# Ordering on the Activation engine between the early edge products and the second-pass node stages that share a PSUM bank

A Trainium2 kernel in raw Bass, reviewed for correctness before it was run.

## The reference

~~~python
import numpy as np
import jax
import jax.numpy as jnp
def _softmax(x, axis=-1):
    return jax.nn.softmax(x, axis=axis)
def _gelu(x):
    return jax.nn.gelu(x, approximate=True)
def _silu(x):
    return jax.nn.silu(x)
def _sigmoid(x):
    return jax.nn.sigmoid(x)
def _layernorm(x, axis=-1, eps=1e-05):
    m = jnp.mean(x, axis=axis, keepdims=True)
    v = jnp.var(x, axis=axis, keepdims=True)
    return (x - m) / jnp.sqrt(v + eps)
def _scatter_add(tgt, idx, src, axis=0):
    return tgt.at[idx].add(src)
def _segment_sum(src, seg, n):
    return jax.ops.segment_sum(src, seg, n)
kernel_name = 'mk_gnn_resnorm_d2_gnn_r8_8e4340'
def setup_inputs(seed: int=0):
    np.random.seed(seed)
    _w = jnp.asarray
    def _rec_inputs():
        import jax
        import jax.numpy as jnp
        _gk = jax.random.key(seed)
        x = -0.0003713 + 1 * jax.random.normal(jax.random.fold_in(_gk, 1), (6250, 256), jnp.float32)
        _s = jax.random.randint(jax.random.fold_in(_gk, 2), (50000,), 0, 6250, jnp.int32)
        _d = jax.random.randint(jax.random.fold_in(_gk, 3), (50000,), 0, 6250, jnp.int32)
        _loop = jnp.arange(6250, dtype=jnp.int32)
        src = jnp.concatenate([_s, _d, _loop])
        dst = jnp.concatenate([_d, _s, _loop])
        _o = jnp.argsort(dst, stable=True)
        src = src[_o]
        dst = dst[_o]
        edge_attr_256 = 5.93493e-05 + 1.00006 * jax.random.normal(jax.random.fold_in(_gk, 11), (106250, 256), jnp.float32)
        return (x, src, dst, edge_attr_256)
    x, src, dst, edge_attr_256 = _rec_inputs()
    def _L0_gnn_setup():
        import jax, jax.numpy as jnp
        import numpy as np
        N, E, D = (6250, 37500, 256)
        BN_EPS = 1e-05
        def _bn(z, gamma, beta, mean, var):
            return (z - mean) * jax.lax.rsqrt(var + BN_EPS) * gamma + beta
        key = jax.random.key(seed)
        ks = jax.random.split(key, 8)
        s = 1.0 / np.sqrt(D)
        return {'x': jax.random.normal(ks[0], (N, D), dtype=jnp.float32), 'edge_index': jax.random.randint(ks[1], (2, E), 0, N, dtype=jnp.int64), 'edge_attr': jax.random.normal(ks[2], (E, D), dtype=jnp.float32), 'W1': jax.random.normal(ks[3], (D, D), dtype=jnp.float32) * s, 'b1': jnp.zeros((D,), jnp.float32), 'W2': jax.random.normal(ks[4], (D, D), dtype=jnp.float32) * s, 'b2': jnp.zeros((D,), jnp.float32), 'bn1_gamma': jnp.ones((D,), jnp.float32), 'bn1_beta': jnp.zeros((D,), jnp.float32), 'bn1_mean': jnp.zeros((D,), jnp.float32), 'bn1_var': jnp.ones((D,), jnp.float32), 'bn2_gamma': jnp.ones((D,), jnp.float32), 'bn2_beta': jnp.zeros((D,), jnp.float32), 'bn2_mean': jnp.zeros((D,), jnp.float32), 'bn2_var': jnp.ones((D,), jnp.float32)}
    _L0_gnn_all = _L0_gnn_setup()
    _L0_gnn_in = {k: v for k, v in _L0_gnn_all.items() if k in ('W1', 'b1', 'W2', 'b2', 'bn1_gamma', 'bn1_beta', 'bn1_mean', 'bn1_var', 'bn2_gamma', 'bn2_beta', 'bn2_mean', 'bn2_var')}
    del _L0_gnn_all
    def _L1_gnn_setup():
        import jax, jax.numpy as jnp
        import numpy as np
        N, E, D = (2500, 40000, 256)
        EPS = 1e-05
        def _layer_norm(x, gamma, beta):
            mu = jnp.mean(x, axis=-1, keepdims=True)
            var = jnp.mean(jnp.square(x - mu), axis=-1, keepdims=True)
            return (x - mu) * jax.lax.rsqrt(var + EPS) * gamma + beta
        key = jax.random.key(seed)
        ks = jax.random.split(key, 12)
        s = 1.0 / np.sqrt(D)
        s2 = 1.0 / np.sqrt(2 * D)
        return {'node_embeddings': jax.random.normal(ks[0], (N, D), jnp.float32), 'edge_index': jax.random.randint(ks[1], (2, E), 0, N, jnp.int64), 'edge_embeddings': jax.random.normal(ks[2], (E, D), jnp.float32), 'W1m': jax.random.uniform(ks[3], (D, D), jnp.float32, -s, s), 'b1m': jnp.zeros((D,), jnp.float32), 'W2m': jax.random.uniform(ks[4], (D, D), jnp.float32, -s, s), 'b2m': jnp.zeros((D,), jnp.float32), 'W1u': jax.random.uniform(ks[5], (D, 2 * D), jnp.float32, -s, s), 'b1u': jnp.zeros((2 * D,), jnp.float32), 'W2u': jax.random.uniform(ks[6], (2 * D, D), jnp.float32, -s2, s2), 'b2u': jnp.zeros((D,), jnp.float32), 'gamma': jnp.ones((D,), jnp.float32), 'beta': jnp.zeros((D,), jnp.float32)}
    _L1_gnn_all = _L1_gnn_setup()
    _L1_gnn_in = {k: v for k, v in _L1_gnn_all.items() if k in ('W1m', 'b1m', 'W2m', 'b2m', 'W1u', 'b1u', 'W2u', 'b2u', 'gamma', 'beta')}
    del _L1_gnn_all
    return {'x': x, 'src': src, 'dst': dst, 'edge_attr_256': edge_attr_256, 'L0_gnn_W1': _L0_gnn_in['W1'], 'L0_gnn_b1': _L0_gnn_in['b1'], 'L0_gnn_W2': _L0_gnn_in['W2'], 'L0_gnn_b2': _L0_gnn_in['b2'], 'L0_gnn_bn1_gamma': _L0_gnn_in['bn1_gamma'], 'L0_gnn_bn1_beta': _L0_gnn_in['bn1_beta'], 'L0_gnn_bn1_mean': _L0_gnn_in['bn1_mean'], 'L0_gnn_bn1_var': _L0_gnn_in['bn1_var'], 'L0_gnn_bn2_gamma': _L0_gnn_in['bn2_gamma'], 'L0_gnn_bn2_beta': _L0_gnn_in['bn2_beta'], 'L0_gnn_bn2_mean': _L0_gnn_in['bn2_mean'], 'L0_gnn_bn2_var': _L0_gnn_in['bn2_var'], 'L1_gnn_W1m': _L1_gnn_in['W1m'], 'L1_gnn_b1m': _L1_gnn_in['b1m'], 'L1_gnn_W2m': _L1_gnn_in['W2m'], 'L1_gnn_b2m': _L1_gnn_in['b2m'], 'L1_gnn_W1u': _L1_gnn_in['W1u'], 'L1_gnn_b1u': _L1_gnn_in['b1u'], 'L1_gnn_W2u': _L1_gnn_in['W2u'], 'L1_gnn_b2u': _L1_gnn_in['b2u'], 'L1_gnn_gamma': _L1_gnn_in['gamma'], 'L1_gnn_beta': _L1_gnn_in['beta']}
def reference(x, src, dst, edge_attr_256, L0_gnn_W1, L0_gnn_b1, L0_gnn_W2, L0_gnn_b2, L0_gnn_bn1_gamma, L0_gnn_bn1_beta, L0_gnn_bn1_mean, L0_gnn_bn1_var, L0_gnn_bn2_gamma, L0_gnn_bn2_beta, L0_gnn_bn2_mean, L0_gnn_bn2_var, L1_gnn_W1m, L1_gnn_b1m, L1_gnn_W2m, L1_gnn_b2m, L1_gnn_W1u, L1_gnn_b1u, L1_gnn_W2u, L1_gnn_b2u, L1_gnn_gamma, L1_gnn_beta):
    import jax
    import jax.numpy as jnp
    def _L0_gnn_ref(x, edge_index, edge_attr, W1, b1, W2, b2, bn1_gamma, bn1_beta, bn1_mean, bn1_var, bn2_gamma, bn2_beta, bn2_mean, bn2_var):
        import jax, jax.numpy as jnp
        import numpy as np
        N, E, D = (6250, 37500, 256)
        BN_EPS = 1e-05
        def _bn(z, gamma, beta, mean, var):
            return (z - mean) * jax.lax.rsqrt(var + BN_EPS) * gamma + beta
        src, dst = (edge_index[0], edge_index[1])
        msg = jax.nn.relu(x[src] + edge_attr)
        agg = jax.ops.segment_sum(msg, dst, num_segments=x.shape[0])
        conv_out = x + agg
        h = x + conv_out
        f = _bn(h, bn1_gamma, bn1_beta, bn1_mean, bn1_var)
        f = jax.nn.gelu(f @ W1.T + b1, approximate=False)
        f = f @ W2.T + b2
        return _bn(h + f, bn2_gamma, bn2_beta, bn2_mean, bn2_var)
    def _L1_gnn_ref(node_embeddings, edge_index, edge_embeddings, W1m, b1m, W2m, b2m, W1u, b1u, W2u, b2u, gamma, beta):
        import jax, jax.numpy as jnp
        import numpy as np
        N, E, D = (2500, 40000, 256)
        EPS = 1e-05
        def _layer_norm(x, gamma, beta):
            mu = jnp.mean(x, axis=-1, keepdims=True)
            var = jnp.mean(jnp.square(x - mu), axis=-1, keepdims=True)
            return (x - mu) * jax.lax.rsqrt(var + EPS) * gamma + beta
        src = edge_index[0]
        dst = edge_index[1]
        n = node_embeddings.shape[0]
        h = node_embeddings[src] + edge_embeddings
        h = jax.nn.gelu(h @ W1m + b1m, approximate=False)
        messages = h @ W2m + b2m
        agg = jax.ops.segment_sum(messages, dst, num_segments=n)
        deg = jax.ops.segment_sum(jnp.ones((dst.shape[0], 1), node_embeddings.dtype), dst, num_segments=n)
        agg = agg / jnp.maximum(deg, 1.0)
        u = jax.nn.gelu(agg @ W1u + b1u, approximate=False) @ W2u + b2u
        return _layer_norm(node_embeddings + u, gamma, beta)
    edge_index = jnp.stack([src, dst])
    x = _layernorm(x + _L0_gnn_ref(x, edge_index, edge_attr_256, L0_gnn_W1, L0_gnn_b1, L0_gnn_W2, L0_gnn_b2, L0_gnn_bn1_gamma, L0_gnn_bn1_beta, L0_gnn_bn1_mean, L0_gnn_bn1_var, L0_gnn_bn2_gamma, L0_gnn_bn2_beta, L0_gnn_bn2_mean, L0_gnn_bn2_var), axis=-1)
    x = _layernorm(x + _L1_gnn_ref(x, edge_index, edge_attr_256, L1_gnn_W1m, L1_gnn_b1m, L1_gnn_W2m, L1_gnn_b2m, L1_gnn_W1u, L1_gnn_b1u, L1_gnn_W2u, L1_gnn_b2u, L1_gnn_gamma, L1_gnn_beta), axis=-1)
    return x
_drawn_inputs = setup_inputs
def setup_inputs(seed=0):
    import zlib
    import numpy as np
    out = dict(_drawn_inputs(seed))
    spreads = {'L0_gnn_b1': (0.0, 0.8),
     'L0_gnn_b2': (0.0, 0.633),
     'L0_gnn_bn1_gamma': (1.0, 0.2),
     'L0_gnn_bn1_beta': (0.0, 0.8),
     'L0_gnn_bn1_mean': (0.0, 0.8),
     'L0_gnn_bn1_var': (1.0, 0.2),
     'L0_gnn_bn2_gamma': (1.0, 0.2),
     'L0_gnn_bn2_beta': (0.0, 0.789),
     'L0_gnn_bn2_mean': (0.0, 0.692),
     'L0_gnn_bn2_var': (1.0, 0.2),
     'L1_gnn_b1m': (0.0, 0.8),
     'L1_gnn_b2m': (0.0, 0.8),
     'L1_gnn_b1u': (0.0, 0.531),
     'L1_gnn_b2u': (0.0, 0.304),
     'L1_gnn_gamma': (1.0, 0.2),
     'L1_gnn_beta': (0.0, 0.1)}
    factors = {'L1_gnn_W1m': 4.119, 'L1_gnn_W2m': 2.903, 'L1_gnn_W1u': 2.812}
    for name, (base, spread) in spreads.items():
        noise = np.random.default_rng([zlib.crc32(name.encode()), seed]).standard_normal(out[name].shape)
        drawn = base * np.exp(spread * noise) if base else spread * noise
        out[name] = jnp.asarray(drawn.astype(out[name].dtype))
    for name, factor in factors.items():
        out[name] = (out[name] * factor).astype(out[name].dtype)
    return out
~~~

## The kernel before

This version failed with a data race:

~~~text
RaceCondition: Single-core race (core 0)
WRITE(bank3) without proper synchronization with prior op READ(bank3) which is Activation instruction #1397, but this WRITE is only synchronized with Activation instructions through #1394.
Prior Instruction I-13221 : ACT TensorCopy wait:S[early_out]>=96 out=[dt.float32@node_set+4096:[[5632, 128], [1, 512]]] in=[dt.float32@bank3_set:[[512, 128], [1, 512]]]  update:S[early_kept]++1
Current Instruction I-13236 : ACT TensorCopy wait:S[a_xab]>=54 out=[dt.float32@bank3_set:[[512, 128], [1, 242]]] in=[dt.float32@acc_set+12660:[[18990, 128], [1, 242]]]  update:S[b_over]++1
~~~

Parts that the change does not touch are left out, as marked.

~~~python
from collections import namedtuple
from contextlib import ExitStack
import numpy as np
import concourse.bass as bass
from concourse import mybir
ALU = mybir.AluOpType
ACT = mybir.ActivationFunctionType
AX_X = mybir.AxisListType.X
F32 = mybir.dt.float32
F32R = mybir.dt.float32r
I32 = mybir.dt.int32
P = 128
D = 256
KD = D // P
TILES = 8
PAIRS = TILES // 2
GROUP = TILES * P
WIN = 80
CHUNK = 242
BLK = 2
ROUND = 16
PER_ROUND = ROUND // PAIRS
ERING = 8
AHEAD = 3
ZBANKS = 4
EPS = 1e-5
OUTSIDE = -1.0e6
RSQRT_GUESS = 1597463007.0
VT = ["L0_b1", "L0_b2", "bn1_gamma", "bn1_beta", "bn1_mean", "bn1_var",
      "bn2_gamma", "bn2_beta", "bn2_mean", "bn2_var", "b2m", "b2u", "b1u_lo", "b1u_hi"]
VR = ["b1m", "gamma", "beta"]
A_AT, B_AT = 24, 30
STAGES_A = dict(xt=-10, xc=0, h=0, hx=1, z1=1, d0=1, d1=2, d2=3, g=3, z2=4, u=7, uT=8, y0=8, y1=9, st=10, dev0=11, dev1=12,
                x1=13, yr=14, xa=15, xb=16, y=16, xab=18)
STAGES_B = dict(xa=0, xb=8, over=-1, q=0, v0=3, g0=4, v1=7, g=8, w0=11, w1=12, r=13, dev0=16, dev1=17, t=20, s=21, ss=24,
                o=33, out=35)
DEV_A, DEV_B = 17, 17
ENDING = 80
NO = -10 ** 6
LAST_A = dict(
# ... lines 41 to 47 left out
LAST_B = dict(
# ... lines 49 to 53 left out
LAST_SUMS = 7
COPIES = (None, -16, -14, -11, -6, -3, 3)
TURNS = (-16, -14, -12, -8, -3, 0, 10)
ADDITIONS = (-16, -14, -12, -10, -5, -2, 2)
EARLY = 2
MADE_EARLY = tuple(range(3, 31, 4))
LAST_PAIRS = (0, 2, 4, 5)
ROOTS = ((-2, 0), (-1, 0), (-2, 1), (0, 0), (-1, 1), (1, 0), (0, 1), (1, 1))
# ... lines 62 to 82 left out
def build(nc, x, xT, src, dst, edge, edgeT, w1T, w2T, w1m, w2mT, w1u, w2u, vt, vr, out):
    N = x.shape[0]
    E = edge.shape[0]
    full = E // GROUP
    G = -(-E // GROUP)
    M = G * PAIRS
    repeated = G * GROUP - E
    NW = -(-N // WIN)
    NPAD = N + WIN
    R = N // CHUNK
    ROUNDS = R + 1
    left = N - R * CHUNK
    C = R + 2
    H2 = w1u.shape[1]
    KH = H2 // P
    TURN = 512 - (KD + 1) * WIN
# ... lines 99 to 102 left out
    LOOP_A, LOOP_B = (3, ROUNDS - 1), (4, ROUNDS - 1)
    A_END, B_END = M + max(LAST_A["degrees"]), M + max(n for places in LAST_B.values() for n in places if n is not None)
    LAST = C - 5
# ... lines 106 to 139 left out
    y_dram = nc.dram_tensor("y_scratch", [N, D], F32, kind="Internal").ap()
    xa_dram = nc.dram_tensor("xa_scratch", [N, D], F32, kind="Internal").ap()
    xb_dram = nc.dram_tensor("xb_scratch", [N, D], F32, kind="Internal").ap()
    z_early = nc.dram_tensor("z_early_scratch", [len(MADE_EARLY), P, 2 * D], F32, kind="Internal").ap()
    z_dram = nc.dram_tensor("z_scratch", [G, P, AHEAD * D], F32, kind="Internal").ap()
    with ExitStack() as ctx:
        def sb(name, shape, dt=F32):
            return ctx.enter_context(nc.sbuf_tensor(name, shape, dt))
        def sem(name):
            return ctx.enter_context(nc.semaphore(name))
        def sems(name, n):
            return [sem(f"{name}{i}") for i in range(n)]
        bank = [ctx.enter_context(nc.psum_tensor(f"bank{i}", [P, 512], F32)) for i in range(8)]
# ... lines 153 to 159 left out
        with ExitStack() as first:
            def sb_first(name, shape):
                return first.enter_context(nc.sbuf_tensor(name, shape, F32))
# ... lines 163 to 188 left out
        bmu, bmu_lo = sb("bmu", [2, H2], F32R), sb("bmu_lo", [1, H2], F32R)
        vt_sb = sb("vt_sb", [P, len(VT), KD])
        vr_sb = sb("vr_sb", [P, len(VR) + 1, D])
        bn_v, bn_r, bn_t2 = (sb(n, [P, 2 * KD]) for n in ("bn_v", "bn_r", "bn_t2"))
        bn_s, bn_c, bn_t = (sb(n, [P, 2, KD]) for n in ("bn_s", "bn_c", "bn_t"))
# ... lines 194 to 255 left out
        def row(name, rows, blocks):
            i = len(VR) if name == "b2u" else VR.index(name)
            return vr_sb[0:rows, i, :].unsqueeze(1).broadcast_to([rows, blocks, D])
        win_in, vt_in, w1m_in, consts_in = map(sem, ("win_in", "vt_in", "w1m_in", "consts_in"))
# ... lines 260 to 267 left out
        ez_in, z_out = sems("ez_in", 2), sems("z_out", 2)
        early_in, early_made, early_kept, early_out, early_summed = (
            sems("early_in", 2), sem("early_made"), sem("early_kept"), sem("early_out"), sem("early_summed"))
        z_kept0, z_kept, z_put = map(sem, ("z_kept0", "z_kept", "z_put"))
        e_moved = sem("e_moved")
# ... lines 273 to 348 left out
        def early_at(i, s):
            return [k for k, n in enumerate(MADE_EARLY) if known(i) and ROUND * i + s == n]
        early_e = [node[:, 6 + a, :].rearrange("p (k e) -> p k e", k=KD) for a in range(2)]
        early_z = node[:, 8, :]
# ... lines 353 to 357 left out
        def _(sp):
# ... lines 359 to 369 left out
            sp.dma_start(b2u_row[:], vt[:, VT.index("b2u"):VT.index("b2u") + 1, :].rearrange("p a k -> a k p"),
                         allow_slow_non_contiguous=True).then_inc(consts_in, 16)
            sp.dma_start(vr_sb[:, 0:len(VR), :], vr.partition_broadcast(P)).then_inc(consts_in, 16)
            def load_again(n, early=False):
                g, j = divmod(n, PAIRS)
                slot = n % ERING
                k = 3 * (g - G + EARLY) + j
                if early and g == G - 1 and j >= 2:
                    sp.wait_ge(early_out, 16 * len(MADE_EARLY))
                    for half in ((0, D), (D, 2 * D)) if j == 2 else ((0, 2 * D),):
                        sp.dma_start(e_all[:, slot, slice(*half)], z_early[k, :, slice(*half)]).then_inc(e_in[slot], 16)
                    return
                if j < 3 and early and k >= 0:
                    first, last = early_tiles(k)[1:]
                    sp.wait_ge(early_out, 16 * len(MADE_EARLY))
                    sp.dma_start(e_all[:, slot, (first - 2 * j) * D:(last - 2 * j) * D],
                                 z_early[k, :, (first - 2 * j) * D:(last - 2 * j) * D]).then_inc(e_in[slot], 16)
# ... lines 387 to 463 left out
            def early_columns(n):
                for k in [0, 1] * (n == 0) + [k + 2 for k, at in enumerate(MADE_EARLY[:-2]) if at + 2 == n]:
                    g, first, last = early_tiles(k)
                    if k < 2:
# ... lines 468 to 470 left out
                    sp.dma_start(early_e[k % 2][:, :, 0:(last - first) * P], edge_columns(g, first, last)
                                 ).then_inc(early_in[k % 2], 16)
                for k, at in enumerate(MADE_EARLY):
                    if at + 2 == n:
                        sp.wait_ge(early_kept, k + 1)
                        sp.dma_start(z_early[k], early_z).then_inc(early_out, 16)
            def prefill():
# ... lines 478 to 547 left out
            deviation_x(1, 0, 2, 3)
            pool.wait_ge(lists_made, 4)
            pool.wait_ge(pair_summed, M)
            pool.wait_ge(y_out, 16 * C)
            for n in range(M):
                if n == 12:
                    pool.wait_ge(xab_out, 32 * C)
                    pool.wait_ge(a_clear, C)
                if n >= ROUND:
                    pool.wait_ge(added, M + n - ROUND + 1)
                gather(y_dram, lambda g, u: src_u[:, u, g:g + 1], n, tile_of(*divmod(n, ROUND)))
            for k, (c, second) in enumerate(roots):
                if ending(c):
                    deviation_x(c - R, second, 9 if second else 6, 4 + k)
                    continue
                pool.wait_ge(last_dev[c - R + 2], 5 if second else 2)
                at = slice(BLK, 2 * BLK) if second else slice(0, BLK)
                if c == R - 2 and second:
                    pool.wait_ge(b_o, c)
                elif c == R - 2:
                    pool.wait_ge(b_dev, DEV_B * (R - 2))
                    pool.wait_ge(b_o, c - 1)
                    at = slice(0, 2 * BLK)
                deviation(small_b(c), rows, at, 4 + k)
        @block.scalar
        def _(act):
            whole = full // 16 * 16
            for i, array in enumerate((dst, src)):
                for g0, g1 in ((0, whole), (whole, full)):
                    act.dma_start(ends_i[i][g0:g1, :], array[g0 * GROUP:g1 * GROUP].rearrange("(g e) -> g e", e=GROUP)
                                  ).then_inc(ends_in[i], 16)
                act.dma_start(ends_i[i][full:G, :], array[E - GROUP:E].rearrange("(a e) -> a e", a=1)
                              ).then_inc(ends_in[i], 16)
            act.dma_start(win_i[:, 0:full], dst[0:full * GROUP].rearrange("(a g e) -> a g e", a=1, e=GROUP)[:, :, 0],
                          allow_slow_non_contiguous=True).then_inc(win_in, 16)
            act.dma_start(win_i[:, full:G], dst[E - GROUP:E - GROUP + 1].rearrange("(a b) -> a b", a=1)
                          ).then_inc(win_in, 16)
            act.wait_ge(acc_zero, 1)
            act.copy(acc[:], zero[:].unsqueeze(2).broadcast_to([P, KD + 1, NPAD])).then_inc(acc_zero, 1)
            act.wait_ge(bn_made, 1)
            act.wait_ge(general_made, 1)
            is_general = act.value_load(general[0:1, 0:1], min_val=0, max_val=1)
            def keep_weights():
                act.wait_ge(w_fused, 1)
                for k in range(KD):
                    act.copy(wmu_sb[:, k, :], bank[2 + k][:]).then_inc(w_kept, 1)
            def keep_bias():
                act.wait_ge(w_fused, 2)
                act.copy(bmu[0:1, :], bank[2][0:1, :]).then_inc(w_kept, 1)
            def node_a(i, s):
                for c in due_a("xc", i, s):
                    w, t = span(c)[1], tiles_a(c)
                    if ending(c):
                        act.wait_ge(xt_x_in, 16)
                        act.wait_ge(pair_summed, M - ROUND + (2 if c == R else 2 * PAIRS))
                    else:
                        act.wait_ge(xt_in, 16 * c + 16)
                    if later(c):
                        act.wait_ge(a_u, c)
                    for k in range(KD):
                        last = act.activation(t.xc[:, k, 0:w], t.xt[:, k, 0:w], ACT.Identity, bias=bn_c[:, 1, k:k + 1])
                    last.then_inc(a_xc, 1)
                for c in due_a("g", i, s):
                    w, t = span(c)[1], tiles_a(c)
                    act.wait_ge(a_z1, c + 1)
                    if later(c):
                        act.wait_ge(a_z2, c)
                    for k in range(KD):
                        last = act.activation(t.g[:, k, 0:w], node_bank(c, 0)[:, k * CHUNK:k * CHUNK + w], ACT.Gelu,
                                              bias=b1_f[:, k:k + 1])
                    last.then_inc(a_g, 1)
                for c in due_a("x1", i, s):
                    if ending(c):
                        continue
                    (rows, blocks), m = rows_of(c), small(c)
                    act.wait_ge(a_rs, c + 1)
                    for b in range(blocks):
                        x1 = node_bank(c, 1)[0:rows, b * D:(b + 1) * D]
                        last = act.activation(x1, x1, ACT.Identity, bias=m.nb[0:rows, b:b + 1], scale=m.rs[0:rows, b:b + 1])
                    last.then_inc(a_x1, 1)
            def node_b(i, s):
                for c in due_b("over", i, s):
                    if known(c) and c == 0:
                        act.wait_ge(a_clear, C)
                        act.wait_ge(a_xab, 2 * C)
                    else:
                        act.wait_ge(b_r, c)
                    act.copy(v_bank(c, 0)[:, 0:span(c)[1]], acc[:, KD, nodes(c)]).then_inc(b_over, 1)
                for half, (stage, made, done) in enumerate((("g0", b_v0, b_g0), ("g", b_v, b_g))):
                    for c in due_b(stage, i, s):
                        w, t = span(c)[1], tiles_b(c)
                        act.wait_ge(made, c + 1)
                        if later(c):
                            act.wait_ge(b_w, c)
                        for k in range(KD):
                            last = act.activation(t.g2[:, half, k, 0:w], v_bank(c, half)[:, k * CHUNK:k * CHUNK + w],
                                                  ACT.Gelu, bias=vec(("b1u_lo", "b1u_hi")[half], k))
                        last.then_inc(done, 1)
                for c in due_b("o", i, s):
                    (rows, blocks), t, m = rows_of(c), tiles_b(c), small_b(c)
                    act.wait_ge(b_nb, c + 1)
                    if later(c) and not apart_b(c):
                        act.wait_ge(o_out, 16 * c)
                    for b in range(blocks):
                        act_scale = m.rs[0:rows, blocks + b:blocks + b + 1]
                        last = act.activation(t.o[0:rows, b, :], t.s[0:rows, b, :], ACT.Identity,
                                              bias=m.nb[0:rows, b:b + 1], scale=act_scale)
                    last.then_inc(b_o, 1)
            def move_edges(i, s):
                act.wait_ge(e_in[s % ERING], e_used(i, s))
                if not (known(i) and ROUND * i + s < 2):
                    act.wait_ge(added, ROUND * i + s - 1)
                act.copy(e_bank(s)[:], e_all[:, s % ERING, :]).then_inc(e_moved, 1)
            def relu(i, s):
                if last_pair(i, s):
                    act.wait_ge(half_added, 1)
                    act.activation(m_sb[s][:, 0:1, :], m_sb[s][:, 0:1, :], ACT.Relu).then_inc(half_made, 1)
                    act.wait_ge(added, M)
                    act.activation(m_sb[s][:, 1:2, :], m_sb[s][:, 1:2, :], ACT.Relu).then_inc(act_made, 1)
                    return
                act.wait_ge(added, ROUND * i + s + 1)
                act.activation(m_sb[s], m_sb[s], ACT.Relu).then_inc(act_made, 1)
            def keep_two(i, q):
                act.wait_ge(pair_summed, PAIRS * (PER_ROUND * i + q) + 2)
                if not (known(i) and PER_ROUND * i + q < 2):
                    act.wait_ge(z_out[q % 2], 32 * i + 16 * (q // 2))
                act.copy(zc_sb[q % 2][:, 0:2 * D], ahead_bank[0][:]).then_inc(z_kept0, 1)
            def keep_third(i, q):
                act.wait_ge(pair_summed, PAIRS * (PER_ROUND * i + q) + PAIRS)
                act.copy(zc_sb[q % 2][:, 2 * D:3 * D], ahead_bank[1][:, 0:D]).then_inc(z_kept, 1)
            def keep_early(k):
                act.wait_ge(early_made, k + 1)
                if k:
                    act.wait_ge(early_out, 16 * k)
                act.copy(early_z, bank[3][:]).then_inc(early_kept, 1)
            def put_z(i, s, taken):
                act.wait_ge(e_in[s % ERING], e_used_again(i, s))
                if not (known(i) and ROUND * i + s < ZBANKS):
                    act.wait_ge(taken, ROUND * i + s - ZBANKS + 1)
                lo = D if s % PAIRS == 2 and not (taken is act_low and early(i, s)) else tile_of(i, s) * D
                if s % PAIRS == 2 and lo:
                    act.wait_ge(z_made, 3 * (PER_ROUND * i + s // PAIRS) + 3)
                act.copy(z_bank(s)[:, lo:2 * D], e_all[:, s % ERING, lo:2 * D]).then_inc(z_put, 1)
            def gelu(i, s):
                if last_pair(i, s):
                    act.wait_ge(pair_summed, 2 * M - ZBANKS)
                    act.wait_ge(half_added, 2)
                    act.activation(m_sb[s][:, 0:1, :], m_sb[s][:, 0:1, :], ACT.Gelu).then_inc(half_made, 1)
                    act.wait_ge(added, 2 * M)
                    act.activation(m_sb[s][:, 1:2, :], m_sb[s][:, 1:2, :], ACT.Gelu).then_inc(act_made, 1)
                    return
                act.wait_ge(added, M + ROUND * i + s + 1)
                if early(i, s) and s % PAIRS < 3:
                    act.wait_ge(early_summed, (ROUND * i + s - M) // PAIRS * 3 + 3 * EARLY + s % PAIRS + 1)
                if s % PAIRS == 3 and not (known(i) and ROUND * i + s < ZBANKS):
                    act.wait_ge(pair_summed, M + ROUND * i + s - ZBANKS + 1)
                z, hi = (a[:, tile_of(i, s) * D:2 * D] for a in (z_bank(s), m_hi[s % ZBANKS]))
                if whole_message(i, s):
                    t = tile_of(i, s)
                    act.activation(m_sb[s][:, t:2, :], z.rearrange("p (t d) -> p t d", d=D), ACT.Gelu).then_inc(act_made, 1)
                    return
                act.activation(hi, z, ACT.Gelu).then_inc(act_high, 1)
                act.activation(z, z, ACT.Gelu).then_inc(act_made, 1)
            def copy_sums(first, i, q):
                h = PER_ROUND * i + q
                act.wait_ge(pair_summed, first + PAIRS * h + PAIRS)
                act.copy(sum_n[q % 2][:], bank[q % 2][0:WIN, 0:D + 1]).then_inc(sum_copied, 1)
            def first_pass(i, s):
                if not known(i) or i * ROUND + s < M:
                    relu(i, s)
                after = (i, s + 2) if s + 2 < ROUND else (i + 1, s + 2 - ROUND)
                if not known(i) or ROUND * after[0] + after[1] < M:
                    move_edges(*after)
                q, j = divmod(s, PAIRS)
                if j == 3 and (not known(i) or PER_ROUND * i + q < G - 1):
                    keep_two(i, q)
                before = (i, q - 1) if q else (i - 1, PER_ROUND - 1)
                if j == 0 and (not known(i) or 0 <= PER_ROUND * before[0] + before[1] < G):
                    if not (known(i) and i * ROUND + s == M):
                        keep_third(*before)
                    copy_sums(0, *before)
                if known(i) and i == 0:
                    if s == 8:
                        keep_weights()
                    if s == 11:
                        keep_bias()
                node_a(i, s)
            def second_pass(i, s):
                q, j = divmod(s, PAIRS)
                if not known(i) or i * ROUND + s < M:
                    if j == 1 and not early(i, s):
                        put_z(i, s + 1, act_low)
                    gelu(i, s)
                    if j == 1 and not early(i, s):
                        put_z(i, s + 2, act_low)
                    ahead = divmod(ROUND * i + s + 2, ROUND) if known(i) else (i, s)
                    if early(*ahead) and ROUND * i + s + 2 < M:
                        put_z(*ahead, act_low)
                for k in early_at(i, s - 1):
                    keep_early(k)
                before = (i, q - 2) if q >= 2 else (i - 1, q - 2 + PER_ROUND)
                if j == 0 and (not known(i) or 0 <= PER_ROUND * before[0] + before[1] < G - LAST_SUMS + 1):
                    copy_sums(M, *before)
                if last_group(COPIES, i, s):
                    copy_sums(M, *last_group(COPIES, i, s))
                node_b(i, s)
            def relu_general(i, q):
                for j in range(PAIRS):
                    move_edges(i, PAIRS * q + j)
                    relu(i, PAIRS * q + j)
                keep_two(i, q)
                keep_third(i, q)
            def gelu_general(i, q):
                for j in range(2, PAIRS):
                    put_z(i, PAIRS * q + j, gen_added)
                for j in range(PAIRS):
                    s = PAIRS * q + j
                    act.wait_ge(gen_added, ROUND * i + s + 1)
                    act.activation(m_sb[s], m_sb[s], ACT.Gelu).then_inc(act_made, 1)
            with act.If(is_general > 0):
                keep_weights()
                keep_bias()
                groups(act, relu_general, 1, ROUNDS)
                rounds(act, node_a, *LOOP_A, A_END)
                groups(act, gelu_general, 1, ROUNDS)
                rounds(act, node_b, *LOOP_B, B_END)
            with act.Else():
                move_edges(0, 0)
                move_edges(0, 1)
                rounds(act, first_pass, *LOOP_A, A_END)
                rounds(act, second_pass, *LOOP_B, B_END)
        @block.tensor
        def _(pe):
            def turn_ends(i, by_place, to):
                rows = ends_f[i].rearrange("g (p u) -> g u p" if by_place else "g (u p) -> g u p", u=TILES)
                for u in range(TILES):
                    last = pe.transpose(bank[to + u // 4][:, u % 4 * G:(u % 4 + 1) * G], rows[:, u, :], ident[0:G, 0:G])
                last.then_inc(lists_turned, 1)
            pe.wait_ge(consts_made, 6)
            pe.wait_ge(ends_ready, 1)
            turn_ends(0, True, 0)
            pe.wait_ge(extent_ready, 1)
            pe.matmul(bank[4][:, 0:1], ones[:], extent[:, 2:3], start=True, stop=True).then_inc(counted, 1)
            pe.wait_ge(ends_ready, 2)
            turn_ends(1, True, 2)
            turn_ends(0, False, 6)
            pe.wait_ge(lists_made, 1)
            turn_ends(1, False, 0)
            pe.wait_ge(lists_made, 4)
            pe.wait_ge(w1m_in, 16)
            is_general = pe.value_load(general[0:1, 0:1], min_val=0, max_val=1)
            def fuse_weights():
                pe.wait_ge(consts_in, 16 * 6)
                for i in range(KD):
                    for k in range(KD):
                        last = pe.matmul(bank[2 + i][:], w2mT_sb[:, k, i * P:(i + 1) * P], w1u_sb[:, k, :],
                                         start=(k == 0), stop=(k == KD - 1))
                last.then_inc(w_fused, 1)
            def fuse_bias():
                pe.wait_ge(vt_in, 16)
                pe.wait_ge(w_kept, KD)
                for k in range(KD):
                    pe.matmul(bank[2][0:1, :], vec("b2m", k), w1u_sb[:, k, :], start=(k == 0), stop=(k == KD - 1))
                pe.matmul(bank[3][:, 0:D], ones[0:1, :], b2u_row[:].rearrange("a k p -> a (k p)"), start=True, stop=True
                          ).then_inc(w_fused, 1)
            def fuse_norms():
                pe.wait_ge(w_kept, KD + 3)
                pe.wait_ge(bn_made, 1)
                for k in range(KD):
                    pe.matmul(bank[2][:, 0:D], ones[:], w1m_sb[:, k, :], start=(k == 0), stop=(k == KD - 1))
                for m in range(KD):
                    for k in range(KD):
                        last = pe.matmul(bank[2][:, D + m:D + m + 1], w1T_sb[:, k, m * P:(m + 1) * P], bn_c[:, 0, k:k + 1],
                                         start=(k == 0), stop=(k == KD - 1))
                last.then_inc(w_fused, 1)
            def dense(psum, weights, values, w):
                for i in range(KD):
                    for k in range(KD):
                        last = pe.matmul(psum[:, i * CHUNK:i * CHUNK + w], weights[:, k, i * P:(i + 1) * P],
                                         values[:, k, 0:w], start=(k == 0), stop=(k == KD - 1))
                return last
            def node_a(i, s):
                for c in due_a("z1", i, s):
                    pe.wait_ge(a_h, c + 1)
                    if ending(c):
                        if c == R:
                            pe.wait_ge(added, M - 1)
                        else:
                            pe.wait_ge(acc_done, G - 1)
                    elif later(c):
                        pe.wait_ge(a_yr, c)
                    else:
                        pe.wait_ge(w_kept, KD + 4)
                    dense(node_bank(c, 0), w1T_sb, tiles_a(c).h, span(c)[1]).then_inc(a_z1, 1)
                for c in due_a("z2", i, s):
                    pe.wait_ge(a_g, c + 1)
                    dense(node_bank(c, 0), w2T_sb, tiles_a(c).g, span(c)[1]).then_inc(a_z2, 1)
                for c in due_a("uT", i, s):
                    rows, blocks = rows_of(c)
                    pe.wait_ge(a_u, c + 1)
                    if ending(c):
                        if c == R:
                            pe.wait_ge(added, M)
                        else:
                            pe.wait_ge(z_kept, G - 1)
                    if later(c):
                        pe.wait_ge(a_xab, 2 * c)
                    for b in range(blocks):
                        for k in range(KD):
                            last = pe.transpose(node_bank(c, 1)[0:rows, b * D + k * P:b * D + (k + 1) * P],
                                                tiles_a(c).u[:, k, b * rows:(b + 1) * rows], ident[:])
                    last.then_inc(a_uT, 1)
                for b in range(BLK):
                    for c in due_a(("y0", "y1")[b], i, s):
                        rows, blocks = rows_of(c)
                        for k in range(KD):
                            last = pe.matmul(node_bank(c, 0)[0:rows, b * D:(b + 1) * D],
                                             tiles_a(c).u[:, k, b * rows:(b + 1) * rows],
                                             w1c_sb[:, k, :], start=(k == 0), stop=(k == KD - 1))
                        if b == blocks - 1:
                            last.then_inc(a_y, 1)
            def node_b(i, s):
                for half, (stage, made) in enumerate((("v0", b_v0), ("v1", b_v))):
                    for c in due_b(stage, i, s):
                        w, t = span(c)[1], tiles_b(c)
                        if half and not ending(c):
                            pe.wait_ge(b_g0, c + 1)
                        if not half:
                            pe.wait_ge(b_q, c + 1)
                            if known(c) and c == 0:
                                pe.wait_ge(bias_in, 16)
                            if later(c):
                                pe.wait_ge(b_r, c)
                        for f in range(KD):
                            psum = v_bank(c, half)[:, f * CHUNK:f * CHUNK + w]
                            m = slice((half * KD + f) * P, (half * KD + f + 1) * P)
                            for k in range(KD):
                                pe.matmul(psum, wmu_sb[:, k, m], t.q[:, k, 0:w], start=(k == 0), stop=False)
                            last = pe.matmul(psum, bmu[:, m], t.some[:, 0:w], start=False, stop=True)
                        last.then_inc(made, 1)
                for b in range(BLK):
                    for c in due_b(("w0", "w1")[b], i, s):
                        rows, blocks = rows_of(c)
                        if b == 0:
                            pe.wait_ge(b_g, c + 1)
                            if known(c) and c == 0:
                                pe.wait_ge(w2u_in, 16)
                        for k in range(KH):
                            last = pe.matmul(w_bank(c)[0:rows, b * D:(b + 1) * D],
                                             tiles_b(c).g2[:, k // KD, k % KD, b * rows:(b + 1) * rows],
                                             w2u_sb[:, k, :], start=(k == 0), stop=(k == KH - 1))
                        if b == blocks - 1:
                            last.then_inc(b_w, 1)
            def turn_sums(psum, sums, degrees):
                for k in range(KD):
                    last = pe.matmul(psum[:, TURN + k * WIN:TURN + (k + 1) * WIN], sums[:, k * P:(k + 1) * P],
                                     ident[0:WIN, 0:WIN], start=True, stop=True, is_transpose=True, skip_group_check=True)
                if degrees:
                    last = pe.matmul(psum[:, TURN + KD * WIN:512], sums[:, D:D + 1].broadcast_to([WIN, P]),
                                     ident[0:WIN, 0:WIN], start=True, stop=True, skip_group_check=True)
                return last
            def tile_sums(psum, selection, slot, u):
                return pe.matmul(psum[:, 0:D + 1], selection[:, u, :].bitcast(F32), m_all[:, slot, u % 2, 0:D + 1],
                                 start=(u == 0), stop=(u == TILES - 1), skip_group_check=True)
            def sum_all_windows(h, q):
                pe.sem_inc(gen_go, 1)
                with pe.Fori(0, NW) as k:
                    n = h * NW + k
                    pe.wait_ge(gen_sel, n + 1)
                    pe.wait_ge(gen_acc, n + 1)
                    for u in range(TILES):
                        last = tile_sums(bank[0], sel[0], PAIRS * q + u // 2, u)
                    last.then_inc(gen_seg, 1)
                    pe.wait_ge(gen_copied, n + 1)
                    turn_sums(bank[0], sum_n[0], True).then_inc(gen_turned, 1)
                pe.wait_ge(gen_seg, (h + 1) * NW)
                pe.sem_inc(pair_summed, PAIRS)
            def ahead(i, q, a):
                if a == 0:
                    pe.wait_ge(ez_in[q % 2], ez_used(i, q))
                if a != 1 and not (known(i) and PER_ROUND * i + q < 1):
                    pe.wait_ge(z_kept if a else z_kept0, PER_ROUND * i + q)
                for k in range(KD):
                    last = pe.matmul(ahead_bank[a // 2][:, a % 2 * D:(a % 2 + 1) * D],
                                     ez_sb[q % 2][:, k, a * P:(a + 1) * P],
                                     w1m_sb[:, k, :], start=(k == 0), stop=(k == KD - 1))
                return last
            def sums(i, s):
                q, j = divmod(s, PAIRS)
                g = PER_ROUND * i + q
                if last_pair(i, s):
                    pe.wait_ge(half_made, 1)
                    tile_sums(bank[q % 2], sel[q % 2], s, TILES - 2)
                    pe.wait_ge(act_made, M)
                    return tile_sums(bank[q % 2], sel[q % 2], s, TILES - 1)
                pe.wait_ge(act_made, ROUND * i + s + 1)
                if j % 2 == 0:
                    pe.wait_ge(sel_made, 2 * g + j // 2 + 1)
                if j == 0:
                    if not (known(g) and g < 2):
                        pe.wait_ge(acc_done, g - 1)
# ... lines 949 to 968 left out
            def make_early(k):
                pe.wait_ge(early_in[k % 2], 16 * (k // 2 + 1))
                if k:
                    pe.wait_ge(early_kept, k)
                g, first, last = early_tiles(k)
                for t in range(first, last):
# ... lines 975 to 1082 left out
        def _(dve):
# ... lines 1084 to 1165 left out
            def keep_rest():
                dve.wait_ge(w_kept, KD + 1)
                dve.tensor_tensor(bmu_lo[:], bank[2][0:1, :], bmu[0:1, :].bitcast(F32), ALU.subtract).then_inc(w_kept, 1)
                dve.tensor_copy(vr_sb[:, len(VR), :], bank[3][:, 0:D]).then_inc(w_kept, 1)
            def keep_norms():
                dve.wait_ge(w_fused, 3)
# ... lines 1172 to 1537 left out
            def node_tiles_left(stored):
# ... lines 1539 to 1543 left out
                for a in range(2):
                    dve.wait_ge(z_out[a], 16 * len(range(a, stored, 2)))
            dve.wait_ge(acc_zero, 2)
            with dve.If(is_general > 0):
# ... lines 1548 to 1566 left out
def kernel(**inputs):
# ... lines 1568 to 1573 left out
    arrays = {
# ... lines 1575 to 1577 left out
        "w1u": a["L1_gnn_W1u"], "w2u": a["L1_gnn_W2u"],
        "vt": np.stack(per_feature).reshape(len(VT), KD, P).transpose(2, 0, 1),
        "vr": np.stack([a["L1_gnn_b1m"], a["L1_gnn_gamma"], a["L1_gnn_beta"]]),
    }
    arrays = {k: np.ascontiguousarray(v) for k, v in arrays.items()}
    nc = bacc.Bacc("TRN2", target_bir_lowering=False, num_devices=1)
    args = {k: nc.dram_tensor(f"in_{k}", v.shape, mybir.dt.from_np(v.dtype), kind="ExternalInput").ap()
            for k, v in arrays.items()}
    out = nc.dram_tensor("out", list(a["x"].shape), F32, kind="ExternalOutput").ap()
# ... lines 1587 to 1590 left out
~~~

## The change

During the first steps of the second pass, the kernel computes edge products for the last two groups ahead of time. It makes them in `bank[3]`, copies each to `early_z`, and stores it in `z_early`. The node stages of the second pass then take the same bank for their own work. The change makes the Activation engine wait for its last early copy to finish before it goes on to those stages.

~~~diff
--- before.py
+++ after.py
@@ -744,8 +744,10 @@
                     if early(*ahead) and ROUND * i + s + 2 < M:
                         put_z(*ahead, act_low)
                 for k in early_at(i, s - 1):
                     keep_early(k)
+                    if k == len(MADE_EARLY) - 1:
+                        act.wait_ge(early_kept, k + 1)
                 before = (i, q - 2) if q >= 2 else (i - 1, q - 2 + PER_ROUND)
                 if j == 0 and (not known(i) or 0 <= PER_ROUND * before[0] + before[1] < G - LAST_SUMS + 1):
                     copy_sums(M, *before)
                 if last_group(COPIES, i, s):
~~~

## The check

The check is the build for the chip, then a run in the instruction-level simulator with its race detector on. The run must end, and the outputs must be finite and agree with the reference within bounds. The ways it can end:

A. it passes
B. a data race: two accesses to the same memory (SBUF, PSUM or DRAM) that nothing orders, a PSUM bank conflict among them
C. a semaphore race: a wait that different increments can meet, or an increment or clear that is not ordered with a wait and can change what the wait sees
D. deadlock or hang: instructions wait on each other for ever, whether the build finds the cycle, the simulator stops, or the run times out
E. NaN or inf turns up in an output or on the way
F. wrong values: finite, but they differ from the reference by more than the check allows
G. a read of memory that was never written or still holds another tile's data, or an access out of bounds
H. the build refuses the kernel: no space, an operand or instruction that the hardware rules do not allow, or a check of the builder such as low-precision accumulation
I. the chip stops the program with an error

## The review, before the run

**Which copy raced.** `MADE_EARLY = tuple(range(3, 31, 4))` is 3, 7, 11, 15, 19, 23, 27, so there are seven entries and the last `k` is 6. The race report's prior read waits for `early_out >= 96`, which is 16·6, so it is `keep_early(6)`. The guard `k == len(MADE_EARLY) - 1` selects that copy. The current write waits for `a_xab >= 54`. With R = 6250 // 242 = 25, C is 27 and 2C is 54, so it is the `over` copy of chunk 0.

**Order in the program.** `early_at(i, s - 1)` makes the last copy run at step 28, in round 1 at s = 12. `over` has offset -1 from `B_AT` = 30, so it falls at step 29. The new wait therefore precedes the write in the same instruction stream. Step 28 is in an unrolled round, since `LOOP_B` starts at 4, and `known(i)` leaves `early_at` empty inside the runtime loop.

**The count.** Only `keep_early` increments `early_kept`, once per copy, so it reaches 7 when copy 6 completes. `act.wait_ge(early_kept, 7)` cannot be met by any other set of increments. The increment sits on the copy itself. The Trainium skill's PSUM page says that an update attached to an engine instruction fires on its completion, so the read of `bank[3]` has finished when the wait passes.

**Deadlock.** Copy 6 waits for `early_made >= 7` and `early_out >= 96`. The store of product 5 supplies the last of the 96, and needs only `early_kept >= 6`. The PE needs `early_kept >= 6` for its seventh product. Nothing needed by copy 6 lies behind the new wait. The existing SP wait for 7 is met by the same increment.

**Earlier copies.** Copies 0 to 5 are followed on `bank[3]` by the next `make_early`, which waits for `early_kept >= k`. Each `early_z` overwrite waits for `early_out >= 16 * k`, so one store is in flight at a time and `early_out` cannot be filled by a later one.

**Later users of bank 3.** `over` increments `b_over`, and the PE's `v0` waits for `b_q`. The ACT now holds copy 6's completion before it signals `b_over`, so a reader ordered by `b_over` and a PE write ordered by `b_q` inherit it. The PE's own last early product is ordered through `early_made`, the ACT and that same chain.

**General path.** `keep_early` is called only from `second_pass`, so the general branch gets no wait that would never be met. Putting the wait in the shared `node_b` would have hung that branch.

**Least trusted place.** The node buffer is reused after the early phase. `early_e` is `node[:, 6 + a, :]` and `early_z` is `node[:, 8, :]`. The last store of `early_z` is issued at step 29, one step before chunk 0's `xa` and `q` stages. A new writer of slot 8 needs `early_out >= 112`, and the ACT has only waited for 96. The visible wait for 112 is in `load_again` for the last two groups, around step 400. Which slots the B tiles use, and the wait before their first write, are in omitted lines. The earlier run stopped before it could test this, so a second race is the main alternative.

**End of the second pass.** The visible early tail counts agree. For the last eight pairs, `early_summed` asks for 1 to 6 at j below 3. `load_again` uses k = 0 to 5 for j below 3 and k = 6 for the final pair. The split load of k = 5 adds 32 to its `e_in`, which the omitted `e_used_again` must allow for.

**Values and build rules.** The change adds only a wait. Shapes, dtypes, arithmetic and memory are untouched, and the previous version built and ran to step 29.

Chances: A 0.70, B 0.16, C 0.02, D 0.03, E 0.01, F 0.05, G 0.01, H 0.01, I 0.01.

Forecast: A.

## The result

The version passed the check. It also gave the right result on a Trainium2 chip.

## Why

The earlier run and this one differ by a single wait, and they decide the main point. The earlier version stopped on a race in `bank[3]`. This one passed the race detector and gave right values.

**The pair that raced.** The prior read waits for `S[early_out]>=96`. In `keep_early` the wait is `act.wait_ge(early_out, 16 * k)`, so k is 6, the last of the seven entries 3, 7, 11, 15, 19, 23, 27. The write waits for `S[a_xab]>=54`. R is 6250 // 242 = 25, C is 27 and 2C is 54, so it is the `over` copy of chunk 0 in `node_b`.

Both run on the Activation engine, the read first. The report still counted the write as synchronized only through #1394, short of #1397. Program order on one engine was not accepted as completion.

**Why only this copy was open.** After copies 0 to 5, the next producer into the bank is held by `pe.wait_ge(early_kept, k)` in `make_early`. After copy 6 there is no further early product. The write that the report names came from the Activation engine itself, and neither `act.wait_ge(a_clear, C)` nor `act.wait_ge(a_xab, 2 * C)` speaks of the early copies.

**What closes it.** `act.wait_ge(early_kept, k + 1)` with k = 6 asks for 7. In the printed code only the copy in `keep_early` increments `early_kept`, once per copy and on the copy itself. The value 7 therefore means that the seventh read of the bank is complete. The wait stands in `second_pass` right after the copy and ahead of `node_b(i, s)`, so it lies before the write.

**Why it does not hang.** In code order the holder, copy 6, comes before the waiter. Copy 6 needs `early_made` at 7 and `early_out` at 96. The sixth store supplies the last 16 of the 96 and needs `early_kept` at 6 only. The PE's seventh product also needs 6. Nothing that leads to 7 lies behind the new wait.

**The staging tile.** `early_z` is overwritten only after `16 * k` of `early_out`, and each store waits for `early_kept` at k + 1. One store is in flight at a time. The tail loads wait for `16 * len(MADE_EARLY)`, which is 112, before they read `z_early`.

**Slips that would have broken it (not run).**
- A threshold of `k`, that is 6, is met by copy 5 and leaves the reported race open.
- The same wait placed before `keep_early(k)` makes the engine wait for an increment that its own later copy must give, which is a hang.
- The wait placed in `node_b` reaches the general branch as well. That branch runs `node_b` but never `keep_early`, so `early_kept` stays 0 there and the engine stops.

**What is not settled.** The lines that place the B tiles in `node`, and the waits before their first writes, are left out. The clean run shows that any reuse of slot 8 raised no race, but not which line orders it. The reader of `b_over` and the producer of `b_q` are left out too. The race report names a copy that only `second_pass` makes, so the earlier run was not in the general branch; nothing printed shows that branch being run. Nothing shows whether the earlier version would have gone wrong on a chip.

## On a chip

This version gave the right result on a Trainium2 chip, so what stays open includes other timings: one right run does not try every overlap of the engines. For two different engines on one bank and quadrant, the Trainium skill's page on PSUM says that colliding reads can return wrong data near the edge of the overlap even without an error being raised. Nothing shown tells how often the chip run was repeated.

## The review in hindsight

The review was right, and the deciding steps were "The new wait therefore precedes the write in the same instruction stream" and the count that `early_kept` reaches 7 only when copy 6 completes. It tied both instructions of the race report to source lines through 96 = 16·6 and 54 = 2·27, which shows that the guard selects the very copy that raced.

Its deadlock paragraph closed the risk of a hang by finding that copy 6 needs `early_kept` at no more than 6.

The step number 29 for `over` rests on `due_b`, whose definition is left out. The race report supports the order of the two instructions independently of that number. The doubt about slot 8 was fairly marked as resting on lines left out, and the run raised no race there.

## What to carry to other kernels

When one engine reads a PSUM bank and later writes it, do not take program order as proof that the read has finished; look for a wait from which the read's completion follows, or an explicit drain. In a chain of reuse where each step is held by the next producer, check the last step separately, because its successor may belong to another stage. When a wait is added as a repair, count that its threshold needs the last increment, that an increment made by the waiting engine itself comes earlier in its code order, and that every branch reaching the wait also makes the increments.
